# A change to a kernel

A Trainium2 kernel in raw Bass. Each change is traced through the code before it is run; then its result is given, and at the end why.

## The inputs

The reference program's inputs, by name, type and shape:

~~~text
x: float32 [64, 64, 128]
ctx_1024: float32 [64, 64, 128]
L0_attn_w_qkv: float32 [384, 128]
L0_attn_w_out: float32 [128, 128]
L0_xattn_q_w: float32 [128, 128]
L0_xattn_q_b: float32 [128]
L0_xattn_k_w: float32 [128, 128]
L0_xattn_k_b: float32 [128]
L0_xattn_v_w: float32 [128, 128]
L0_xattn_v_b: float32 [128]
L0_xattn_o_w: float32 [128, 128]
L0_xattn_o_b: float32 [128]
L0_ffn_router_w: float32 [128, 8]
L0_ffn_w1: float32 [8, 128, 128]
L0_ffn_w2: float32 [8, 128, 128]
L0_ffn_shared_gate_up: float32 [128, 256]
L0_ffn_shared_down: float32 [128, 128]
L0_ffn_shared_gate_w: float32 [128, 1]
~~~

## The kernel

This version passes the check below. Parts that the changes do not touch are left out, as marked.

~~~python
from contextlib import ExitStack
import numpy as np
import concourse.bass as bass
from concourse import mybir
ALU = mybir.AluOpType
ACT = mybir.ActivationFunctionType
F32 = mybir.dt.float32
F16 = mybir.dt.float16
BF16 = mybir.dt.bfloat16
AX_X = mybir.AxisListType.X
P = 128
D = 128
H, DH, S = 16, 8, 64
TOKENS = 64 * S
TILES = 4
G = TILES * P
NG = TOKENS // G
E = 8
PAIRS = H // 2
BANKS = 8
MASKED = -1.0e30
EPS = 1e-5
SCALE = float(DH) ** -0.5
W_SCALE = 256.0
INV_SCALE = 64.0
W_QA, W_KA, W_VA, W_QB, W_QBR, W_KB, W_KBR, W_VB = range(8)
W_1 = 8
W_UP = W_1 + E + 1
W_2 = W_UP + 1
SHARED = E - 1
W_OA = W_2 + E + 1
W_OB = W_OA + 4
NW = W_OB + 4
NW16 = W_UP + 1
ROUTER = 16
ROWS, BLOCKS = 16 * 3, 16 * 12
STACK = ROWS + BLOCKS
N_LOADS = 9
ZERO_FILLS = 5
def decoder_layer(nc, x, x_t, ctx_t, weights, router, row_consts, v_biases, biases, c_ident, c_masks,
                  c_den_ones, c_spread, c_own_head, out):
    ctx = ExitStack()
    with ctx:
        def sb(name, shape, dt=F32):
            return ctx.enter_context(nc.sbuf_tensor(name, shape, dt))
        def sem(name):
            return ctx.enter_context(nc.semaphore(name))
# ... lines 48 to 54 left out
        bias = sb("bias", [P, 4])
        bias_s = sb("bias_s", [P, 4])
        ident = sb("ident", [P, P])
        masks = sb("masks", [P, 4, S], BF16)
        den_ones = sb("den_ones", [P, 8, 32])
        spread = sb("spread", [P, 8, P], F16)
        own_head = sb("own_head", [P, P])
# ... lines 62 to 66 left out
        xn = sb("xn", [P, TILES, D])
        xt16, ct16 = sb("xt16", [P, 2, G], F16), sb("ct16", [P, 2, G], F16)
        split = {n: sb("split_" + n, [P, 2, G], F16) for n in ("qA", "kA", "qB", "kB")}
        q_rows = {a: sb("q_rows" + a, [P, 4, G], F16) for a in "AB"}
        k_rows = {a: sb("k_rows" + a, [P, 4, G], F16) for a in "AB"}
        q_block = {a: sb("q_block" + a, [P, 4, 4, G], F16) for a in "AB"}
        k_block = {a: sb("k_block" + a, [P, 4, 4, G], F16) for a in "AB"}
        v_block = {a: sb("v_block" + a, [P, TILES, PAIRS, 32]) for a in "AB"}
        neg_max = {a: sb("neg_max" + a, [P, TILES, H]) for a in "AB"}
        neg_max_t = {a: sb("neg_max_t" + a, [H, G], F16) for a in "AB"}
# ... lines 77 to 106 left out
        bank = [ctx.enter_context(nc.psum_tensor(f"bank{i}", [P, 512], F32)) for i in range(BANKS)]
        scratch = {a: nc.dram_tensor("split_" + a, [4, P, G], F16).ap() for a in "AB"}
        score_bank, t_bank = bank[0:2], bank[2:4]
        ctx_bank, y_bank, den_bank, side_bank = bank[4], bank[5], bank[6], bank[7]
        expert_bank = bank[4:6]
        def per_attention(name):
            return {a: sem(name + a) for a in "AB"}
        loaded, pool_const = sem("weights_loaded"), sem("pool_const")
        zeroed = per_attention("zeroed")
        carried = sem("waits_carried")
        warm_written = sem("warm_written")
        w_hi_ready, w_split = sem("w_hi_ready"), sem("w_split")
# ... lines 119 to 128 left out
        scores_stacked, t_stacked = per_attention("scores_stacked"), per_attention("t_stacked")
# ... lines 130 to 132 left out
        max_stacked = per_attention("max_stacked")
# ... lines 134 to 151 left out
        expert_written, expert_added = sem("expert_written"), sem("expert_added")
        def bank_of(e):
            return (e + 1) % 2 if e < 6 else e % 2
        block = ctx.enter_context(nc.Block())
        def steps(step, eng):
            step(0, a=True, b=False, c=False, d=False, nxt=True)
            step(1, a=True, b=True, c=False, d=False, nxt=True)
            step(2, a=True, b=True, c=True, d=False, nxt=True)
            with eng.Fori(3, NG - 1) as n:
                step(n, a=True, b=True, c=True, d=True, nxt=True)
            step(NG - 1, a=True, b=True, c=True, d=True, nxt=False)
            step(NG, a=False, b=True, c=True, d=True, nxt=False)
            step(NG + 1, a=False, b=False, c=True, d=True, nxt=False)
            step(NG + 2, a=False, b=False, c=False, d=True, nxt=False)
        @block.sync
        def _(sp):
# ... lines 168 to 170 left out
            def other_loads():
                sp.dma_start(w[:, W_QB:W_1], weights[:, W_QB:W_1]).then_inc(loaded, 16)
                sp.dma_start(w[:, W_OA:NW], weights[:, W_OA:NW]).then_inc(loaded, 16)
                for dst, src in ((rows3, row_consts), (v_bias, v_biases), (bias, biases), (masks, c_masks), (den_ones, c_den_ones),
                                 (spread, c_spread), (own_head, c_own_head)):
                    sp.dma_start(dst[:], src).then_inc(loaded, 16)
                sp.dma_start(ct[:], ctx_t[0]).then_inc(ct_in, 16)
                sp.dma_start(xn[:], x[0]).then_inc(xn_in, 16)
            def expert_loads():
                sp.dma_start(rw[:], router).then_inc(experts_in, 16)
                sp.dma_start(w[:, W_1:W_OA], weights[:, W_1:W_OA]).then_inc(experts_in, 16)
            def carry(n):
                if not isinstance(n, int):
                    sp.sem_inc(carried, 1)
            def stack_rows(a, part):
                base, order, rows, done = ((0, (0, 0, 1), q_rows, scores_stacked) if part == "q" else
                                           (2, (0, 1, 0), k_rows, t_stacked))
                for s, hl in enumerate(order):
                    src = scratch[a][base + hl].rearrange("(g r) t -> r g t", g=4)
                    sp.dma_start(rows[a][32 * s:32 * s + 32], src).then_inc(done[a], 16)
            def stack_blocks(a, part):
                base, order, blocks, done = ((0, (0, 0, 1), q_block, t_stacked) if part == "q" else
                                             (2, (0, 1, 0), k_block, scores_stacked))
                for s, hl in enumerate(order):
                    src = scratch[a][base + hl].rearrange("(g r) t -> r g t", g=4)
                    for r in range(4):
                        sp.dma_start(blocks[a][32 * s + 8 * r:32 * s + 8 * r + 8, :, r, :],
                                     src[8 * r:8 * r + 8]).then_inc(done[a], 16)
            def spill(a, part):
                base = 0 if part == "q" else 2
                sp.dma_start(scratch[a][base:base + 2].rearrange("s p t -> p s t"),
                             split[part + a][:]).then_inc(spilled[a], 16)
            def maxima(a):
                for r in range(4):
                    sp.dma_start(q_block[a][96 + r:97 + r, :, r, :],
                                 neg_max_t[a][4 * r:4 * r + 4]).then_inc(max_stacked[a], 16)
            def step(n, a, b, c, d, nxt):
                m = n - 1
                if a:
                    sp.wait_ge(max_t_ready["A"], n + 1)
                    carry(n)
                    maxima("A")
                if nxt:
                    sp.wait_ge(scores_stacked["A"], STACK * n + STACK)
                    carry(n)
                    sp.wait_ge(t_stacked["A"], STACK * n + STACK)
                    carry(n)
                    sp.wait_ge(split_ready["A"], 2 * n + 3)
                    carry(n)
# ... lines 220 to 245 left out
                if a:
                    sp.wait_ge(split_ready["B"], 2 * n + 1)
                    carry(n)
                    if b:
                        sp.wait_ge(scores_stacked["B"], STACK * n)
                        carry(n)
                        sp.wait_ge(t_stacked["B"], STACK * n)
                        carry(n)
                    spill("B", "k")
                    sp.wait_ge(spilled["B"], 32 * n + 16)
# ... lines 256 to 278 left out
            spill("A", "q")
            sp.wait_ge(split_ready["A"], 2)
            spill("A", "k")
            sp.wait_ge(zeroed["A"], ZERO_FILLS)
            sp.wait_ge(spilled["A"], 32)
            stack_rows("A", "q")
            stack_blocks("A", "k")
            sp.wait_ge(xt_split, 1)
            sp.dma_start(xt[:], x_t[1]).then_inc(xt_in, 16)
            expert_loads()
            stack_rows("A", "k")
            stack_blocks("A", "q")
            sp.wait_ge(zeroed["B"], ZERO_FILLS)
            sp.sem_inc(stored, 16)
            steps(step, sp)
            sp.wait_ge(xt_in, 16 * NG)
            sp.wait_ge(stored, 16 * NG + 16)
        @block.gpsimd
        def _(pool):
            pool.memset(v_block["A"][:], 0.0).then_inc(zeroed["A"], 1)
            pool.memset(q_block["A"][:], 0.0).then_inc(zeroed["A"], 1)
            pool.memset(half_neg[:], -0.5).then_inc(pool_const, 1)
            pool.memset(eps[:], EPS).then_inc(pool_const, 1)
            pool.memset(seg[:], 1.0).then_inc(pool_const, 1)
            pool.wait_ge(pool_const, 3)
            pool.memset(seg[:, :, 0:1], 0.0).then_inc(pool_const, 1)
            pool.memset(q_block["B"][:], 0.0).then_inc(zeroed["B"], 1)
            pool.memset(v_block["B"][:], 0.0).then_inc(zeroed["B"], 1)
            pool.wait_ge(xt_hi, 2)
            pool.tensor_tensor(xt16[:, 1, :], xt[:], xt16[:, 0, :], ALU.subtract).then_inc(xt_split, 1)
            def rope_sum_and_lo(n, part, k):
                pool.wait_ge(roped_ready, 4 * n + 2 * k)
                pool.tensor_tensor(rope_sum[:], roped[:, 0, :], roped[:, 1, :], ALU.add)\
                    .then_inc(rope_sum_ready, 1)
                pool.wait_ge(rope_sum_ready, 2 * n + k)
                pool.wait_ge(hi_ready["B"], 2 * n + k)
                pool.tensor_tensor(split[part + "B"][:, 1, :], rope_sum[:], split[part + "B"][:, 0, :],
                                   ALU.subtract).then_inc(split_ready["B"], 1)
            def inverse_root(n, j):
                pool.wait_ge(var_ready[j], 4 * n + 4)
                pool.tensor_tensor(veps[:], mean_var[:, :, 1], eps[:], ALU.add).then_inc(veps_ready[j], 1)
                pool.wait_ge(veps_ready[j], n + 1)
                pool.tensor_tensor(rstd[:], veps[:], half_neg[:], ALU.pow).then_inc(rstd_ready[j], 1)
            def bias_residual(n):
                pool.wait_ge(out_bias_ready, 1)
                pool.wait_ge(normed["A"], n + 1)
                pool.tensor_tensor(x1b[:], x1[:], out_bias[:].to_broadcast([P, TILES, D]), ALU.add)\
                    .then_inc(biased, 1)
            def step(n, a, b, c, d, nxt):
                m, k = n - 1, n - 2
                if a:
                    pool.wait_ge(ct_hi, n + 1)
                    pool.tensor_tensor(ct16[:, 1, :], ct[:], ct16[:, 0, :], ALU.subtract).then_inc(ct_split, 1)
                if not b and not c:
                    pool.wait_ge(loaded, 16 * N_LOADS)
                if d:
                    inverse_root(n - 3, "C")
                if a:
                    rope_sum_and_lo(n, "k", 1)
                    inverse_root(n, "A")
                    rope_sum_and_lo(n, "q", 2)
                if b:
                    inverse_root(m, "B")
                    pool.wait_ge(res_ready["B"], m + 1)
                if a:
                    bias_residual(n)
                if nxt:
                    pool.wait_ge(xt_hi, n + 3)
                    pool.tensor_tensor(xt16[:, 1, :], xt[:], xt16[:, 0, :], ALU.subtract).then_inc(xt_split, 1)
            steps(step, pool)
        @block.tensor
        def _(pe):
            def three_products(dst, weights16, slot, moving16):
                pe.matmul(dst, weights16[:, 0, slot, :], moving16[:, 0, :], start=True, stop=False)
                pe.matmul(dst, weights16[:, 0, slot, :], moving16[:, 1, :], start=False, stop=False)
                return pe.matmul(dst, weights16[:, 1, slot, :], moving16[:, 0, :], start=False, stop=True)
            def project(slot, moving):
                return three_products(side_bank[:, :], w16, slot, moving)
            def project_rows(dst, source16, moving16):
                width = moving16[0].shape[-1]
                for t in range(TILES):
                    tokens = slice(t * P, (t + 1) * P)
                    out = dst[:, t * width:(t + 1) * width]
                    pe.matmul(out, source16[:, 0, tokens], moving16[0], start=True, stop=False)
                    pe.matmul(out, source16[:, 0, tokens], moving16[1], start=False, stop=False)
                    mm = pe.matmul(out, source16[:, 1, tokens], moving16[0], start=False, stop=True)
                return mm
            def project_v(slot, source16):
                return project_rows(side_bank, source16, (w16[:, 0, slot, :], w16[:, 1, slot, :]))
            def turn(dst, source):
                for t in range(TILES):
                    mm = pe.transpose(dst[:, t * P:(t + 1) * P], source(t), ident[:])
                return mm
            def half_scores(dst, t, half, a, rows, blocks, mask):
                if a == "B":
                    pe.matmul(dst[:, :].rearrange("p (h k) -> p h k", k=S),
                              masks[:, 0:2, :].rearrange("p b q -> p (b q)"),
                              mask.unsqueeze(1).to_broadcast([P, 8, S]),
                              start=True, stop=False, skip_group_check=True)
                for gg in range(2):
                    g = 2 * half + gg
                    for b in range(2):
                        lo = t * P + 64 * b
                        mm = pe.matmul(dst[64 * b:64 * b + 64, gg * 256:gg * 256 + 256],
                                       rows[a][:, g, lo:lo + 64], blocks[a][:, g, :, lo:lo + 64],
                                       start=(a == "A"), stop=True, skip_group_check=True)
                return mm
            def scores(n, a, t):
                for half in range(2):
                    if t > 0:
                        pe.wait_ge(max_ready[a], 8 * n + 2 * t + half - 1)
                    half_scores(score_bank[half], t, half, a, q_rows, k_block, masks[:, 2, :])\
                        .then_inc(scores_written[a], 1)
            def turn_maxima(n, a):
                pe.wait_ge(max_ready[a], 8 * n + 8)
                for t in range(TILES):
                    mm = pe.transpose(side_bank[0:H, t * P:(t + 1) * P], neg_max[a][:, t, :], ident[:])
                mm.then_inc(max_turned[a], 1)
            def t_scores(n, a, t):
                if t == 0:
                    pe.wait_ge(max_stacked[a], 64 * n + 64)
                for half in range(2):
                    if t > 0:
                        pe.wait_ge(probs_ready[a], 8 * n + 2 * t + half - 1)
                    half_scores(t_bank[half], t, half, a, k_rows, q_block, masks[:, 3, :])\
                        .then_inc(t_written[a], 1)
            def context(n, a, t):
                for i in range(2):
                    pe.wait_ge(probs_ready[a], 8 * n + 2 * t + i + 1)
                    if t == 2 and i == 0:
                        pe.wait_ge(ctx_kept[a], 2 * n + 1)
                    pairs = range(4 * i, 4 * i + 4)
                    for p in pairs:
                        c, at = p % 4, (t % 2) * 256 + i * P
                        mo = pe.matmul(ctx_bank[32 * c:32 * c + 32, at:at + P], v_block[a][:, t, p, :],
                                       probs[:, t % 2, p * P:(p + 1) * P], start=True, stop=True,
                                       skip_group_check=True)
                    if t % 2 == 1 and i == 1:
                        mo.then_inc(ctx_written[a], 1)
                    for p in pairs:
                        c = p % 4
                        md = pe.matmul(den_bank[32 * c:32 * c + 32, 0:P], den_ones[:, 2 * t + i, :],
                                       probs[:, t % 2, p * P:(p + 1) * P], start=(t == 0 and i == 0),
                                       stop=(t == TILES - 1 and i == 1), skip_group_check=True)
                md.then_inc(probs_used[a], 1)
            def spread_sums(n, a, u):
                if u == 0:
                    pe.wait_ge(inv_ready[a], 2 * n + 2)
                else:
                    pe.wait_ge(ctx_n_ready[a], 2 * n + 1)
                for k in range(4):
                    for part in (inv_hi, inv_lo):
                        mm = pe.matmul(y_bank[:, k * P:(k + 1) * P], spread[:, 4 * u + k, :], part[:],
                                       start=(part is inv_hi), stop=(part is inv_lo))
                mm.then_inc(spread_written[a], 1)
            def out_project(n, a, slot):
                pe.wait_ge(ctx_s_ready[a], 2 * n + 2)
                for t in range(TILES):
                    for i in range(2):
                        for b in range(2):
                            mm = pe.matmul(y_bank[64 * b:64 * b + 64, t * P:(t + 1) * P],
                                           ctx_s[:, t, i, :], w[:, slot + 2 * i + b, :],
                                           start=(i == 0), stop=(i == 1), skip_group_check=True)
                mm.then_inc(y_written[a], 1)
            def expert(n, e):
                if e != SHARED:
# ... lines 445 to 460 left out
                for t in range(TILES):
                    mm = pe.matmul(out_bank[:, t * P:(t + 1) * P], source[:, t * P:(t + 1) * P],
                                   w[:, W_2 + e, :], start=True, stop=True)
                mm.then_inc(expert_written, 1)
            def hidden(n, e):
                if e >= 2:
                    pe.wait_ge(silu_ready, (E + 1) * n + e - 1)
                three_products(t_bank[e % 2][:, :], w16, W_1 + e, x2t16).then_inc(h_written, 1)
            def up(n):
                pe.wait_ge(silu_ready, (E + 1) * n + E)
                three_products(t_bank[1][:, :], w16, W_UP, x2t16).then_inc(up_written, 1)
            def step(n, a, b, c, d, nxt):
                m, k = n - 1, n - 2
# ... lines 474 to 479 left out
                    pe.wait_ge(v_placed["A"], 2 * n + 2)
                    turn_maxima(n, "A")
                if b:
                    pe.wait_ge(scores_stacked["B"], STACK * m + STACK)
                    if a:
                        pe.wait_ge(max_ready["A"], 8 * n + 8)
                    scores(m, "B", 0)
# ... lines 487 to 508 left out
                if a:
                    if c:
                        pe.wait_ge(silu_ready, (E + 1) * k + 6)
                    pe.wait_ge(t_stacked["A"], STACK * n + STACK)
                    t_scores(n, "A", 0)
                if b:
                    if nxt:
# ... lines 516 to 535 left out
                if b:
                    if a:
                        pe.wait_ge(probs_ready["A"], 8 * n + 8)
                    elif c:
                        pe.wait_ge(expert_added, (E + 1) * k + 6)
                    pe.wait_ge(t_stacked["B"], STACK * m + STACK)
                    t_scores(m, "B", 0)
                if a:
                    context(n, "A", 3)
# ... lines 545 to 559 left out
                if a:
                    spread_sums(n, "A", 1)
                if nxt:
                    pe.wait_ge(scores_stacked["A"], STACK * n + 2 * STACK)
                    if b:
                        pe.wait_ge(max_ready["B"], 8 * m + 8)
                    else:
# ... lines 567 to 622 left out
                if b:
                    pe.wait_ge(normed["B"], m + 1)
                    turn(t_bank[1], lambda t: x2[:, t, :]).then_inc(x_turned["B"], 1)
                if c:
                    expert(k, 8)
# ... lines 628 to 642 left out
            pe.wait_ge(split_ready["A"], 2)
            project_v(W_VA, xt16).then_inc(v_written["A"], 1)
            pe.wait_ge(v_placed["A"], 2)
            pe.wait_ge(zeroed["A"], ZERO_FILLS)
            pe.wait_ge(scores_stacked["A"], STACK)
            for t in range(TILES):
                scores(0, "A", t)
            turn_maxima(0, "A")
            pe.wait_ge(zeroed["B"], ZERO_FILLS)
            pe.wait_ge(loaded, 16 * N_LOADS)
            for i in range(2):
                mm = pe.matmul(y_bank[:, 0:D], v_bias[:, i, :], w[:, W_OB + 2 * i, :],
                               start=(i == 0), stop=(i == 1))
            mm.then_inc(v_bias_projected, 1)
            pe.wait_ge(w_split, 2)
            steps(step, pe)
        @block.scalar
        def _(act):
            def hi_part(part):
                act.activation(split[part + "A"][:, 0, :], side_bank[:, :], ACT.Copy, scale=1 / W_SCALE)\
                   .then_inc(hi_ready["A"], 1)
            def place_v(a):
                for b in range(2):
                    act.activation(v_block[a][64 * b:64 * b + 64, :, :, 16 * b:16 * b + 16],
                                   side_bank[64 * b:64 * b + 64, :].rearrange("p (t c d) -> p t c d",
                                                                              t=TILES, d=16),
                                   ACT.Copy, scale=1 / W_SCALE).then_inc(v_placed[a], 1)
            def maxima(a):
                act.copy(neg_max_t[a][:], side_bank[0:H, :]).then_inc(max_t_ready[a], 1)
            def exps(n, a, t):
                for half in range(2):
                    act.wait_ge(t_written[a], 8 * n + 2 * t + half + 1)
                    act.activation(probs[:, t % 2, half * 512:half * 512 + 512], t_bank[half][:, :],
                                   ACT.Exp, scale=SCALE).then_inc(probs_ready[a], 1)
            def keep_context(n, a, u):
                act.wait_ge(ctx_written[a], 2 * n + u + 1)
                act.copy(ctx_raw[a][:, 2 * u:2 * u + 2, :].rearrange("p t c -> p (t c)"), ctx_bank[:, :])\
                   .then_inc(ctx_kept[a], 1)
            def load_table(function, at):
                act.activation(warm[:, at:at + 1], half_neg[:, 0:1], function).then_inc(warm_written, 1)
            def silu(n, e):
                act.wait_ge(h_written, (E + 1) * n + e + 1)
                if e >= 2:
                    act.wait_ge(expert_written, (E + 1) * n + e - 1)
                act.activation(act_h[:, e % 2, :], t_bank[e % 2][:, :], ACT.Silu,
                               scale=1 / W_SCALE).then_inc(silu_ready, 1)
            def step(n, a, b, c, d, nxt):
# ... lines 690 to 714 left out
                    exps(n, "A", 0)
# ... lines 716 to 719 left out
                    exps(n, "A", 1)
                    act.wait_ge(probs_used["A"], 4 * n + 1)
                    exps(n, "A", 2)
                    keep_context(n, "A", 0)
                    act.wait_ge(probs_used["A"], 4 * n + 2)
                    exps(n, "A", 3)
# ... lines 726 to 728 left out
                    exps(m, "B", 0)
# ... lines 730 to 734 left out
                    exps(m, "B", 1)
                if b:
                    act.wait_ge(probs_used["B"], 4 * m + 1)
                    exps(m, "B", 2)
# ... lines 739 to 746 left out
                    exps(m, "B", 3)
# ... lines 748 to 768 left out
                if b:
                    act.wait_ge(x_turned["B"], m + 1)
                    act.copy(x2t16[:, 0, :], t_bank[1][:, :]).then_inc(x_hi["B"], 1)
                if b:
                    silu(m, 0)
# ... lines 774 to 779 left out
                    load_table(ACT.Silu, 3)
            def weight_hi(first, last):
                act.activation(w16[:, 0, first:last, :], w[:, first:last, :], ACT.Copy, scale=W_SCALE)\
                   .then_inc(w_hi_ready, 1)
# ... lines 784 to 787 left out
            hi_part("q")
            act.wait_ge(k_written["A"], 1)
            hi_part("k")
            act.wait_ge(zeroed["A"], ZERO_FILLS)
            act.wait_ge(v_written["A"], 1)
            place_v("A")
            act.wait_ge(loaded, 16 * N_LOADS)
# ... lines 795 to 804 left out
        def _(dve):
            def lo_part(part):
                buf = split[part + "A"]
                dve.scalar_tensor_tensor(out=buf[:, 1, :], in0=side_bank[:, :], scalar=1 / W_SCALE,
                                         in1=buf[:, 0, :], op0=ALU.mult, op1=ALU.subtract)\
                   .then_inc(split_ready["A"], 1)
            def rotate(s, col_b):
                dve.scalar_tensor_tensor(
                    out=roped[:, s, :].rearrange("p (b s) -> p b s", s=S),
                    in0=side_bank[:, :].rearrange("p (b s) -> p b s", s=S),
                    scalar=bias_s[:, col_b:col_b + 1],
                    in1=rows3[:, 1:2, S * s:S * s + S].to_broadcast([P, G // S, S]),
                    op0=ALU.add, op1=ALU.mult).then_inc(roped_ready, 1)
            def maxima(n, a, t):
                for half in range(2):
                    dve.wait_ge(scores_written[a], 8 * n + 2 * t + half + 1)
                    dve.tensor_reduce(
                        neg_max[a][:, t, :].rearrange("p (r g) -> p g r", r=4)[:, 2 * half:2 * half + 2, :],
                        score_bank[half][:, :].rearrange("p (g r k) -> p g r k", g=2, k=S),
                        AX_X, ALU.max, negate=True).then_inc(max_ready[a], 1)
            def inverse_sums(n, a):
                dve.wait_ge(probs_used[a], 4 * n + 4)
                dve.reciprocal(inv_den[:], den_bank[:, 0:P]).then_inc(inv_step[a], 1)
                dve.wait_ge(inv_step[a], 2 * n + 1)
                dve.tensor_tensor(inv_own[:], inv_den[:], own_head[:], ALU.mult).then_inc(inv_step[a], 1)
                dve.wait_ge(inv_step[a], 2 * n + 2)
                dve.tensor_copy(inv_hi[:], inv_own[:]).then_inc(inv_ready[a], 1)
                dve.wait_ge(inv_ready[a], 2 * n + 1)
                dve.tensor_tensor(inv_lo[:], inv_own[:], inv_hi[:], ALU.subtract).then_inc(inv_ready[a], 1)
            def normalise(n, a, u):
                tiles = slice(2 * u, 2 * u + 2)
                dve.wait_ge(ctx_kept[a], 2 * n + u + 1)
                dve.wait_ge(spread_written[a], 2 * n + u + 1)
                dve.tensor_tensor(ctx_n[:, tiles].rearrange("p t i r q -> p (t i r q)"), y_bank[:, :],
                                  ctx_raw[a][:, tiles, :].rearrange("p t c -> p (t c)"),
                                  ALU.mult).then_inc(ctx_n_ready[a], 1)
                dve.wait_ge(ctx_n_ready[a], 2 * n + u + 1)
                dve.tensor_tensor(ctx_s[:, tiles], ctx_n[:, tiles, :, 0, :], ctx_n[:, tiles, :, 1, :],
                                  ALU.add).then_inc(ctx_s_ready[a], 1)
            def statistics(n, j, source):
                for t in range(TILES):
                    dve.bn_stats(stats[:, t, :], source[:, t, :]).then_inc(stats_ready[j], 1)
                dve.wait_ge(stats_ready[j], 4 * n + 4)
                if not isinstance(n, int):
                    dve.sem_inc(carried, 1)
                for t in range(TILES):
                    dve.bn_aggr(mean_var[:, t, :], stats[:, t, :]).then_inc(var_ready[j], 1)
            def normed_rows(n, j, source, dst):
                dve.wait_ge(rstd_ready[j], n + 1)
                for t in range(TILES):
                    ins = dve.tensor_scalar(dst[:, t, :], source[:, t, :], mean_var[:, t, 0:1],
                                            rstd[:, t:t + 1], ALU.subtract, ALU.mult)
                ins.then_inc(normed[j], 1)
            def add_residual(n, j, residual):
                dve.wait_ge(y_written[j], n + 1)
                dve.tensor_tensor(res[:].rearrange("p t d -> p (t d)"), y_bank[:, :],
                                  residual[:].rearrange("p t d -> p (t d)"), ALU.add)\
                   .then_inc(res_ready[j], 1)
                dve.wait_ge(res_ready[j], n + 1)
                statistics(n, j, res)
            def bc(a):
                return a.to_broadcast([P, TILES, E])
            done = [0]
            def chain(n, ins):
                done[0] += 1
                ins.then_inc(router_step, 1)
                dve.wait_ge(router_step, ROUTER * n + done[0])
            def router_logits(n):
                done[0] = 0
                dve.wait_ge(logits_written, n + 1)
                chain(n, dve.tensor_scalar(logit[:].rearrange("p t e -> p (t e)"),
                                           den_bank[:, 0:TILES * (E + 1)], 1 / W_SCALE, None, ALU.mult))
                if not isinstance(n, int):
                    dve.sem_inc(carried, 1)
                for t in range(TILES):
                    last = dve.max(top[:, t, :], logit[:, t, 0:E])
                chain(n, last)
                lg, first = logit[:, :, 0:E], top[:, :, 0:1]
                dve.tensor_tensor(small[1][:], lg, bc(first), ALU.subtract).then_inc(logit_ready, 1)
# ... lines 884 to 904 left out
            def shared_hidden(n):
                dve.wait_ge(silu_ready, (E + 1) * n + SHARED + 1)
                dve.wait_ge(up_written, n + 1)
                dve.scalar_tensor_tensor(out=sh_h[:], in0=t_bank[1][:, :], scalar=1 / W_SCALE,
                                         in1=act_h[:, SHARED % 2, :], op0=ALU.mult, op1=ALU.mult)\
                   .then_inc(sh_ready, 1)
# ... lines 911 to 924 left out
            def step(n, a, b, c, d, nxt):
# ... lines 926 to 1008 left out
                if b:
                    router_gates(m)
            def weight_lo(first, last):
                dve.scalar_tensor_tensor(out=w16[:, 1, first:last, :], in0=w[:, first:last, :], scalar=W_SCALE,
                                         in1=w16[:, 0, first:last, :], op0=ALU.mult, op1=ALU.subtract)\
                   .then_inc(w_split, 1)
            def turned_lo(n, a, source, dst):
                dve.wait_ge(x_hi[a], n + 1)
                dve.tensor_tensor(dst[:, 1, :], source[:, :], dst[:, 0, :], ALU.subtract)\
                   .then_inc(xt_ready[a], 1)
            def fill_q_rows(a):
                dve.memset(q_rows[a][96:128], 0.0).then_inc(zeroed[a], 1)
            def fill_k_rows(a):
                dve.memset(k_rows[a][96:128], 1.0).then_inc(zeroed[a], 1)
            dve.memset(k_block["A"][:], 0.0).then_inc(zeroed["A"], 1)
            dve.wait_ge(w_hi_ready, 1)
            weight_lo(W_QA, W_QB)
# ... lines 1026 to 1030 left out
            fill_k_rows("A")
            dve.wait_ge(hi_ready["A"], 2)
            lo_part("k")
            dve.memset(k_block["B"][:], 0.0).then_inc(zeroed["B"], 1)
            fill_q_rows("B")
            fill_k_rows("B")
            dve.wait_ge(loaded, 16 * N_LOADS)
            dve.tensor_scalar(bias_s[:], bias[:], W_SCALE, None, ALU.mult).then_inc(bias_scaled, 1)
            dve.wait_ge(w_hi_ready, 2)
            weight_lo(W_QB, W_1)
            dve.wait_ge(pool_const, 4)
            for t in range(TILES):
                maxima(0, "A", t)
            dve.wait_ge(w_hi_ready, 4)
# ... lines 1045 to 1052 left out
def constants():
    half = DH // 2
# ... lines 1055 to 1057 left out
    rope = np.concatenate([np.tile(np.concatenate([cos, cos]), (H, 1)),
                           np.tile(np.concatenate([-sin, sin]), (H, 1))], axis=1)
    rope = rope / np.float32(W_SCALE)
    masks = np.zeros((P, 4, S), np.float32)
    masks[:S, 0] = masks[:S, 1] = np.eye(S)
    masks[:S, 2] = np.where(np.arange(S)[None, :] > np.arange(S)[:, None], MASKED, 0.0)
    masks[:S, 3] = np.where(np.arange(S)[:, None] > np.arange(S)[None, :], MASKED, 0.0)
    den_ones = np.zeros((P, TILES, 2, 2, TILES, 2, 2), np.float32)
    spread = np.zeros((4, 2, 16, TILES, 2, 4, 2, 2, DH), np.float16)
    own_head = np.zeros((4, 2, 16, 2, S), np.float32)
# ... lines 1068 to 1074 left out
                    for x in range(2):
                        spread[c, x, 4 * t + 2 * b + i, t, i, c, b, x] = 1.0 / INV_SCALE
    return dict(rope=rope, c_ident=np.eye(P, dtype=np.float32),
                c_masks=masks.astype(mybir.dt.np(BF16)), c_den_ones=den_ones.reshape(P, 8, 32),
                c_spread=spread.reshape(P, 8, P), c_own_head=own_head.reshape(P, P))
def kernel(**inputs):
    import concourse.bacc as bacc
    from concourse.bass_utils import run_bass_kernel_spmd
    a = {k: np.ascontiguousarray(v) for k, v in inputs.items()}
    x = a["x"].reshape(NG, TILES, P, D)
    group_t = lambda v: np.ascontiguousarray(v.reshape(NG, G, D).transpose(0, 2, 1))
    def swap_halves(m):
        return m.reshape(H, 2, DH // 2, -1)[:, ::-1].reshape(D, -1)
    def out_slices(m):
        rows = m.T.reshape(2, 4, 2, DH, D)
        slots = np.zeros((2, 2, 4, 2, 2, DH, D), m.dtype)
        for b in range(2):
            slots[:, b, :, b] = rows
        return slots.reshape(4, P, D)
    q_w, k_w, v_w = a["L0_xattn_q_w"], a["L0_xattn_k_w"], a["L0_xattn_v_w"]
    gate_up = a["L0_ffn_shared_gate_up"]
    slots = [a["L0_attn_w_qkv"][i * D:(i + 1) * D].T for i in range(3)]
    slots += [q_w.T, swap_halves(q_w).T, k_w.T, swap_halves(k_w).T, v_w.T]
    w_1, w_2 = a["L0_ffn_w1"], a["L0_ffn_w2"]
    slots += [*w_1[:SHARED], gate_up[:, :D], w_1[SHARED], gate_up[:, D:]]
    slots += [*w_2[:SHARED], a["L0_ffn_shared_down"], w_2[SHARED]]
    slots += [*out_slices(a["L0_attn_w_out"]), *out_slices(a["L0_xattn_o_w"])]
    consts = constants()
    q_b, k_b = a["L0_xattn_q_b"].reshape(D, 1), a["L0_xattn_k_b"].reshape(D, 1)
    row_consts = np.stack([np.broadcast_to(a["L0_xattn_o_b"], (P, D)), consts.pop("rope")], axis=1)
    v_b = np.zeros((4, 2, 2, DH, 2, P), np.float32)
    v_b[:, 0] = a["L0_xattn_v_b"].reshape(2, 4, 2, DH).transpose(1, 2, 3, 0)[..., None]
    arrays = dict(
        x=np.ascontiguousarray(x.transpose(0, 2, 1, 3)),
        x_t=np.concatenate([group_t(a["x"]), group_t(a["x"])[:1]]), ctx_t=group_t(a["ctx_1024"]),
        weights=np.ascontiguousarray(np.stack(slots, axis=1)),
        router=np.concatenate([a["L0_ffn_router_w"], a["L0_ffn_shared_gate_w"]], axis=1),
        row_consts=row_consts, v_biases=v_b.reshape(P, 2, P),
        biases=np.concatenate([q_b, swap_halves(q_b), k_b, swap_halves(k_b)], axis=1), **consts)
    nc = bacc.Bacc("TRN2", target_bir_lowering=False, num_devices=1)
    aps = {k: nc.dram_tensor("in_" + k, v.shape, mybir.dt.from_np(v.dtype), kind="ExternalInput").ap()
           for k, v in arrays.items()}
    out = nc.dram_tensor("out", (NG, P, TILES, D), F32, kind="ExternalOutput").ap()
    decoder_layer(nc, out=out, **aps)
    result = run_bass_kernel_spmd(nc, [{"in_" + k: v for k, v in arrays.items()}], core_ids=[0])
    got = result.results[0]["out"]
    return np.ascontiguousarray(got.transpose(0, 2, 1, 3)).reshape(S, S, D)
~~~

## The check

Each version is built for the chip and then run in the instruction-level simulator with its race detector on. The run must end, and the outputs must be finite and agree with the reference within bounds. A version can fail by a data race, a semaphore race, a deadlock, NaN or inf, wrong values, a read of memory that it has not written, or a refusal by the build. The simulator fills memory that was never written with NaN and refuses most reads of bytes that still belong to an earlier tile.

## Change 1, to the kernel above

~~~diff
--- before.py
+++ after.py
@@ -18,10 +18,10 @@
 E = 8
 PAIRS = H // 2
 BANKS = 8
-MASKED = -1.0e30
 EPS = 1e-5
 SCALE = float(DH) ** -0.5
 W_SCALE = 256.0
+MASK_ROOT = 32768.0
 INV_SCALE = 64.0
 W_QA, W_KA, W_VA, W_QB, W_QBR, W_KB, W_KBR, W_VB = range(8)
 W_1 = 8
@@ -33,10 +33,10 @@
 NW = W_OB + 4
 NW16 = W_UP + 1
 ROUTER = 16
-ROWS, BLOCKS = 16 * 3, 16 * 12
-STACK = ROWS + BLOCKS
+STACK = {"A": 16 * 3 + 16 * 12, "B": 16 * 3 + 16 * 6}
+MAXIMA = {"A": 16 * 4, "B": 16 * 2}
 N_LOADS = 9
-ZERO_FILLS = 5
+ZERO_FILLS = {"A": 5, "B": 8}
 def decoder_layer(nc, x, x_t, ctx_t, weights, router, row_consts, v_biases, biases, c_ident, c_masks,
                   c_den_ones, c_spread, c_own_head, out):
     ctx = ExitStack()
@@ -55,7 +55,7 @@
         bias = sb("bias", [P, 4])
         bias_s = sb("bias_s", [P, 4])
         ident = sb("ident", [P, P])
-        masks = sb("masks", [P, 4, S], BF16)
+        masks = sb("masks", [S, 3, S], F16)
         den_ones = sb("den_ones", [P, 8, 32])
         spread = sb("spread", [P, 8, P], F16)
         own_head = sb("own_head", [P, P])
@@ -67,10 +67,11 @@
         xn = sb("xn", [P, TILES, D])
         xt16, ct16 = sb("xt16", [P, 2, G], F16), sb("ct16", [P, 2, G], F16)
         split = {n: sb("split_" + n, [P, 2, G], F16) for n in ("qA", "kA", "qB", "kB")}
-        q_rows = {a: sb("q_rows" + a, [P, 4, G], F16) for a in "AB"}
-        k_rows = {a: sb("k_rows" + a, [P, 4, G], F16) for a in "AB"}
-        q_block = {a: sb("q_block" + a, [P, 4, 4, G], F16) for a in "AB"}
-        k_block = {a: sb("k_block" + a, [P, 4, 4, G], F16) for a in "AB"}
+        heads_in = {"A": 4, "B": 2}
+        q_rows = {a: sb("q_rows" + a, [P, H // r, G], F16) for a, r in heads_in.items()}
+        k_rows = {a: sb("k_rows" + a, [P, H // r, G], F16) for a, r in heads_in.items()}
+        q_block = {a: sb("q_block" + a, [P, H // r, r, G], F16) for a, r in heads_in.items()}
+        k_block = {a: sb("k_block" + a, [P, H // r, r, G], F16) for a, r in heads_in.items()}
         v_block = {a: sb("v_block" + a, [P, TILES, PAIRS, 32]) for a in "AB"}
         neg_max = {a: sb("neg_max" + a, [P, TILES, H]) for a in "AB"}
         neg_max_t = {a: sb("neg_max_t" + a, [H, G], F16) for a in "AB"}
@@ -112,7 +113,7 @@
         def per_attention(name):
             return {a: sem(name + a) for a in "AB"}
         loaded, pool_const = sem("weights_loaded"), sem("pool_const")
-        zeroed = per_attention("zeroed")
+        zeroed, q_block_clear = per_attention("zeroed"), sem("q_block_clear")
         carried = sem("waits_carried")
         warm_written = sem("warm_written")
         w_hi_ready, w_split = sem("w_hi_ready"), sem("w_split")
@@ -152,6 +153,9 @@
         expert_written, expert_added = sem("expert_written"), sem("expert_added")
         def bank_of(e):
             return (e + 1) % 2 if e < 6 else e % 2
+        def place_masks(dve, rows, kind):
+            dve.tensor_copy(rows, masks[:, kind:kind + 1, :].to_broadcast([S, rows.shape[1], S]))\
+               .then_inc(zeroed["B"], 1)
         block = ctx.enter_context(nc.Block())
         def steps(step, eng):
             step(0, a=True, b=False, c=False, d=False, nxt=True)
@@ -185,25 +189,31 @@
             def stack_rows(a, part):
                 base, order, rows, done = ((0, (0, 0, 1), q_rows, scores_stacked) if part == "q" else
                                            (2, (0, 1, 0), k_rows, t_stacked))
+                first, height = (0, 32) if a == "A" else (S, 16)
                 for s, hl in enumerate(order):
-                    src = scratch[a][base + hl].rearrange("(g r) t -> r g t", g=4)
-                    sp.dma_start(rows[a][32 * s:32 * s + 32], src).then_inc(done[a], 16)
+                    src = scratch[a][base + hl].rearrange("(g r) t -> r g t", r=height)
+                    at = first + height * s
+                    sp.dma_start(rows[a][at:at + height], src).then_inc(done[a], 16)
             def stack_blocks(a, part):
                 base, order, blocks, done = ((0, (0, 0, 1), q_block, t_stacked) if part == "q" else
                                              (2, (0, 1, 0), k_block, scores_stacked))
+                first, height = (0, 32) if a == "A" else (S, 16)
                 for s, hl in enumerate(order):
-                    src = scratch[a][base + hl].rearrange("(g r) t -> r g t", g=4)
-                    for r in range(4):
-                        sp.dma_start(blocks[a][32 * s + 8 * r:32 * s + 8 * r + 8, :, r, :],
-                                     src[8 * r:8 * r + 8]).then_inc(done[a], 16)
+                    src = scratch[a][base + hl].rearrange("(g r) t -> r g t", r=height)
+                    for r in range(heads_in[a]):
+                        at = first + height * s + DH * r
+                        sp.dma_start(blocks[a][at:at + DH, :, r, :],
+                                     src[DH * r:DH * r + DH]).then_inc(done[a], 16)
             def spill(a, part):
                 base = 0 if part == "q" else 2
                 sp.dma_start(scratch[a][base:base + 2].rearrange("s p t -> p s t"),
                              split[part + a][:]).then_inc(spilled[a], 16)
             def maxima(a):
-                for r in range(4):
-                    sp.dma_start(q_block[a][96 + r:97 + r, :, r, :],
-                                 neg_max_t[a][4 * r:4 * r + 4]).then_inc(max_stacked[a], 16)
+                n_r, first = heads_in[a], 96 if a == "A" else 112
+                n_g = H // n_r
+                for r in range(n_r):
+                    sp.dma_start(q_block[a][first + r:first + r + 1, :, r, :],
+                                 neg_max_t[a][n_g * r:n_g * r + n_g]).then_inc(max_stacked[a], 16)
             def step(n, a, b, c, d, nxt):
                 m = n - 1
                 if a:
@@ -211,9 +221,9 @@
                     carry(n)
                     maxima("A")
                 if nxt:
-                    sp.wait_ge(scores_stacked["A"], STACK * n + STACK)
-                    carry(n)
-                    sp.wait_ge(t_stacked["A"], STACK * n + STACK)
+                    sp.wait_ge(scores_stacked["A"], STACK["A"] * (n + 1))
+                    carry(n)
+                    sp.wait_ge(t_stacked["A"], STACK["A"] * (n + 1))
                     carry(n)
                     sp.wait_ge(split_ready["A"], 2 * n + 3)
                     carry(n)
@@ -247,9 +257,9 @@
                     sp.wait_ge(split_ready["B"], 2 * n + 1)
                     carry(n)
                     if b:
-                        sp.wait_ge(scores_stacked["B"], STACK * n)
+                        sp.wait_ge(scores_stacked["B"], STACK["B"] * n)
                         carry(n)
-                        sp.wait_ge(t_stacked["B"], STACK * n)
+                        sp.wait_ge(t_stacked["B"], STACK["B"] * n)
                         carry(n)
                     spill("B", "k")
                     sp.wait_ge(spilled["B"], 32 * n + 16)
@@ -279,7 +289,7 @@
             spill("A", "q")
             sp.wait_ge(split_ready["A"], 2)
             spill("A", "k")
-            sp.wait_ge(zeroed["A"], ZERO_FILLS)
+            sp.wait_ge(zeroed["A"], ZERO_FILLS["A"])
             sp.wait_ge(spilled["A"], 32)
             stack_rows("A", "q")
             stack_blocks("A", "k")
@@ -288,7 +298,7 @@
             expert_loads()
             stack_rows("A", "k")
             stack_blocks("A", "q")
-            sp.wait_ge(zeroed["B"], ZERO_FILLS)
+            sp.wait_ge(zeroed["B"], ZERO_FILLS["B"])
             sp.sem_inc(stored, 16)
             steps(step, sp)
             sp.wait_ge(xt_in, 16 * NG)
@@ -302,7 +312,7 @@
             pool.memset(seg[:], 1.0).then_inc(pool_const, 1)
             pool.wait_ge(pool_const, 3)
             pool.memset(seg[:, :, 0:1], 0.0).then_inc(pool_const, 1)
-            pool.memset(q_block["B"][:], 0.0).then_inc(zeroed["B"], 1)
+            pool.memset(q_block["B"][:], 0.0).then_inc(q_block_clear, 1)
             pool.memset(v_block["B"][:], 0.0).then_inc(zeroed["B"], 1)
             pool.wait_ge(xt_hi, 2)
             pool.tensor_tensor(xt16[:, 1, :], xt[:], xt16[:, 0, :], ALU.subtract).then_inc(xt_split, 1)
@@ -369,25 +379,21 @@
                 for t in range(TILES):
                     mm = pe.transpose(dst[:, t * P:(t + 1) * P], source(t), ident[:])
                 return mm
-            def half_scores(dst, t, half, a, rows, blocks, mask):
-                if a == "B":
-                    pe.matmul(dst[:, :].rearrange("p (h k) -> p h k", k=S),
-                              masks[:, 0:2, :].rearrange("p b q -> p (b q)"),
-                              mask.unsqueeze(1).to_broadcast([P, 8, S]),
-                              start=True, stop=False, skip_group_check=True)
-                for gg in range(2):
-                    g = 2 * half + gg
+            def half_scores(dst, t, half, a, rows, blocks):
+                n_g, width = H // heads_in[a] // 2, heads_in[a] * S
+                for gg in range(n_g):
+                    g = n_g * half + gg
                     for b in range(2):
                         lo = t * P + 64 * b
-                        mm = pe.matmul(dst[64 * b:64 * b + 64, gg * 256:gg * 256 + 256],
+                        mm = pe.matmul(dst[64 * b:64 * b + 64, gg * width:gg * width + width],
                                        rows[a][:, g, lo:lo + 64], blocks[a][:, g, :, lo:lo + 64],
-                                       start=(a == "A"), stop=True, skip_group_check=True)
+                                       start=True, stop=True, skip_group_check=True)
                 return mm
             def scores(n, a, t):
                 for half in range(2):
                     if t > 0:
                         pe.wait_ge(max_ready[a], 8 * n + 2 * t + half - 1)
-                    half_scores(score_bank[half], t, half, a, q_rows, k_block, masks[:, 2, :])\
+                    half_scores(score_bank[half], t, half, a, q_rows, k_block)\
                         .then_inc(scores_written[a], 1)
             def turn_maxima(n, a):
                 pe.wait_ge(max_ready[a], 8 * n + 8)
@@ -396,11 +402,11 @@
                 mm.then_inc(max_turned[a], 1)
             def t_scores(n, a, t):
                 if t == 0:
-                    pe.wait_ge(max_stacked[a], 64 * n + 64)
+                    pe.wait_ge(max_stacked[a], MAXIMA[a] * (n + 1))
                 for half in range(2):
                     if t > 0:
                         pe.wait_ge(probs_ready[a], 8 * n + 2 * t + half - 1)
-                    half_scores(t_bank[half], t, half, a, k_rows, q_block, masks[:, 3, :])\
+                    half_scores(t_bank[half], t, half, a, k_rows, q_block)\
                         .then_inc(t_written[a], 1)
             def context(n, a, t):
                 for i in range(2):
@@ -480,7 +486,7 @@
                     pe.wait_ge(v_placed["A"], 2 * n + 2)
                     turn_maxima(n, "A")
                 if b:
-                    pe.wait_ge(scores_stacked["B"], STACK * m + STACK)
+                    pe.wait_ge(scores_stacked["B"], STACK["B"] * (m + 1))
                     if a:
                         pe.wait_ge(max_ready["A"], 8 * n + 8)
                     scores(m, "B", 0)
@@ -509,7 +515,7 @@
                 if a:
                     if c:
                         pe.wait_ge(silu_ready, (E + 1) * k + 6)
-                    pe.wait_ge(t_stacked["A"], STACK * n + STACK)
+                    pe.wait_ge(t_stacked["A"], STACK["A"] * (n + 1))
                     t_scores(n, "A", 0)
                 if b:
                     if nxt:
@@ -538,7 +544,7 @@
                         pe.wait_ge(probs_ready["A"], 8 * n + 8)
                     elif c:
                         pe.wait_ge(expert_added, (E + 1) * k + 6)
-                    pe.wait_ge(t_stacked["B"], STACK * m + STACK)
+                    pe.wait_ge(t_stacked["B"], STACK["B"] * (m + 1))
                     t_scores(m, "B", 0)
                 if a:
                     context(n, "A", 3)
@@ -560,7 +566,7 @@
                 if a:
                     spread_sums(n, "A", 1)
                 if nxt:
-                    pe.wait_ge(scores_stacked["A"], STACK * n + 2 * STACK)
+                    pe.wait_ge(scores_stacked["A"], STACK["A"] * (n + 2))
                     if b:
                         pe.wait_ge(max_ready["B"], 8 * m + 8)
                     else:
@@ -643,12 +649,12 @@
             pe.wait_ge(split_ready["A"], 2)
             project_v(W_VA, xt16).then_inc(v_written["A"], 1)
             pe.wait_ge(v_placed["A"], 2)
-            pe.wait_ge(zeroed["A"], ZERO_FILLS)
-            pe.wait_ge(scores_stacked["A"], STACK)
+            pe.wait_ge(zeroed["A"], ZERO_FILLS["A"])
+            pe.wait_ge(scores_stacked["A"], STACK["A"])
             for t in range(TILES):
                 scores(0, "A", t)
             turn_maxima(0, "A")
-            pe.wait_ge(zeroed["B"], ZERO_FILLS)
+            pe.wait_ge(zeroed["B"], ZERO_FILLS["B"])
             pe.wait_ge(loaded, 16 * N_LOADS)
             for i in range(2):
                 mm = pe.matmul(y_bank[:, 0:D], v_bias[:, i, :], w[:, W_OB + 2 * i, :],
@@ -788,7 +794,7 @@
             hi_part("q")
             act.wait_ge(k_written["A"], 1)
             hi_part("k")
-            act.wait_ge(zeroed["A"], ZERO_FILLS)
+            act.wait_ge(zeroed["A"], ZERO_FILLS["A"])
             act.wait_ge(v_written["A"], 1)
             place_v("A")
             act.wait_ge(loaded, 16 * N_LOADS)
@@ -818,9 +824,11 @@
             def maxima(n, a, t):
                 for half in range(2):
                     dve.wait_ge(scores_written[a], 8 * n + 2 * t + half + 1)
+                    n_r = heads_in[a]
+                    n_g = H // n_r // 2
                     dve.tensor_reduce(
-                        neg_max[a][:, t, :].rearrange("p (r g) -> p g r", r=4)[:, 2 * half:2 * half + 2, :],
-                        score_bank[half][:, :].rearrange("p (g r k) -> p g r k", g=2, k=S),
+                        neg_max[a][:, t, :].rearrange("p (r g) -> p g r", r=n_r)[:, n_g * half:n_g * half + n_g, :],
+                        score_bank[half][:, :].rearrange("p (g r k) -> p g r k", g=n_g, k=S),
                         AX_X, ALU.max, negate=True).then_inc(max_ready[a], 1)
             def inverse_sums(n, a):
                 dve.wait_ge(probs_used[a], 4 * n + 4)
@@ -1031,13 +1039,18 @@
             fill_k_rows("A")
             dve.wait_ge(hi_ready["A"], 2)
             lo_part("k")
-            dve.memset(k_block["B"][:], 0.0).then_inc(zeroed["B"], 1)
+            dve.memset(k_block["B"][S:P], 0.0).then_inc(zeroed["B"], 1)
             fill_q_rows("B")
             fill_k_rows("B")
             dve.wait_ge(loaded, 16 * N_LOADS)
             dve.tensor_scalar(bias_s[:], bias[:], W_SCALE, None, ALU.mult).then_inc(bias_scaled, 1)
             dve.wait_ge(w_hi_ready, 2)
             weight_lo(W_QB, W_1)
+            place_masks(dve, q_rows["B"][0:S].rearrange("p c (b s) -> p (c b) s", s=S), 0)
+            place_masks(dve, k_block["B"][0:S].rearrange("p c x (b s) -> p (c x b) s", s=S), 1)
+            place_masks(dve, k_rows["B"][0:S].rearrange("p c (b s) -> p (c b) s", s=S), 0)
+            dve.wait_ge(q_block_clear, 1)
+            place_masks(dve, q_block["B"][0:S].rearrange("p c x (b s) -> p (c x b) s", s=S), 2)
             dve.wait_ge(pool_const, 4)
             for t in range(TILES):
                 maxima(0, "A", t)
@@ -1058,10 +1071,8 @@
     rope = np.concatenate([np.tile(np.concatenate([cos, cos]), (H, 1)),
                            np.tile(np.concatenate([-sin, sin]), (H, 1))], axis=1)
     rope = rope / np.float32(W_SCALE)
-    masks = np.zeros((P, 4, S), np.float32)
-    masks[:S, 0] = masks[:S, 1] = np.eye(S)
-    masks[:S, 2] = np.where(np.arange(S)[None, :] > np.arange(S)[:, None], MASKED, 0.0)
-    masks[:S, 3] = np.where(np.arange(S)[:, None] > np.arange(S)[None, :], MASKED, 0.0)
+    later = np.arange(S)[None, :] > np.arange(S)[:, None]
+    masks = np.stack([np.eye(S), -1.0 * later, -1.0 * later.T], axis=1).astype(np.float16) * np.float16(MASK_ROOT)
     den_ones = np.zeros((P, TILES, 2, 2, TILES, 2, 2), np.float32)
     spread = np.zeros((4, 2, 16, TILES, 2, 4, 2, 2, DH), np.float16)
     own_head = np.zeros((4, 2, 16, 2, S), np.float32)
@@ -1075,7 +1086,7 @@
                     for x in range(2):
                         spread[c, x, 4 * t + 2 * b + i, t, i, c, b, x] = 1.0 / INV_SCALE
     return dict(rope=rope, c_ident=np.eye(P, dtype=np.float32),
-                c_masks=masks.astype(mybir.dt.np(BF16)), c_den_ones=den_ones.reshape(P, 8, 32),
+                c_masks=masks, c_den_ones=den_ones.reshape(P, 8, 32),
                 c_spread=spread.reshape(P, 8, P), c_own_head=own_head.reshape(P, P))
 def kernel(**inputs):
     import concourse.bacc as bacc
~~~

### Trace

1. Hunks in order.
- Constants: `MASKED` goes and `MASK_ROOT = 32768.0` comes. `STACK` is a dict, A 48+192=240 and B 48+96=144. `MAXIMA` is A 64, B 32. `ZERO_FILLS` is A 5, B 8.
- Buffers: `masks` becomes [64,3,64] F16. B's `q_rows`/`k_rows` become [128,8,512]; B's blocks become [128,8,2,512].
- New semaphore `q_block_clear` and helper `place_masks`, which increments `zeroed["B"]`.
- Sync: `stack_rows`, `stack_blocks`, `maxima` and the wait counts.
- Pool: the memset of `q_block["B"]` now signals `q_block_clear`.
- PE: the mask matmul goes, `half_scores` is general in heads per group, and the counts change.
- ACT: dict lookup only.
- Vector: the reduce views, a memset of `k_block["B"][S:P]`, four mask copies.
- Host: masks built as fp16.

2. Do the stacking counts agree? For B, `stack_rows` issues 3 DMAs, 48. `stack_blocks` issues 3*2=6, 96. `scores_stacked["B"]` takes q rows plus k blocks, 144 per group; `t_stacked["B"]` takes k rows plus q blocks, 144. PE waits `STACK["B"] * (m + 1)`: 144 at m=0, 288 at m=1, 144*NG at the last. For the spill at n=1 Sync waits 144, which is all of group 0. A gives 3+12=15 DMAs, 240, and `STACK["A"] * (n + 2)` equals the former expression. Every group waits for its full total. `maxima("B")` issues 2 DMAs, 32, matching `MAXIMA["B"]`.

3. Does `zeroed["B"]` reach 8? Increments: Pool `v_block` 1; Vector `k_block`, `fill_q_rows`, `fill_k_rows` 3; `place_masks` 4. The total is 8, and the Pool clear of `q_block` is no longer counted there. Both waiters ask for all 8, so no subset from another engine can satisfy them. A keeps Pool 2, `k_block` 1, fills 2: 5.

4. Can the Pool memset race the mask copy into `q_block["B"]`? The memset covers all partitions, the copy 0-63. Vector executes `dve.wait_ge(q_block_clear, 1)` first, and the increment sits on the memset itself. The Trainium skill's GPSIMD page says completion means the writes have landed on all eight cores. Sync's later DMAs into the upper partitions wait for 8, which includes this copy, hence the clear. Ordered.

5. Could the extra waits form a cycle? The Pool memset precedes Pool's wait on `xt_hi`; its only earlier wait is `pool_const` at 3, from its own memsets. Vector's mask copies follow `w_hi_ready` at 2, and `maxima(0, "A", t)` already stood behind that wait. Sync now reaches `steps` only after the copies, but its first wait there is `max_t_ready["A"]` at 1, which needs `turn_maxima(0, "A")`, hence Vector maxima after the copies anyway. PE's wait for zeroed B comes after A's scores and turn; Vector meets the copies before A's maxima without needing PE at that point. The left-out ACT lines produce `w_hi_ready`; Sync's step work could not have preceded Vector's passing of it before either. No new cycle shows.

6. Who writes each partition of the B operands?
- `q_rows`: 0-63 identity copy; DMAs with at = 64, 80, 96, height 16, cover 64-111; 112-127 hold the 0.0 fill of `[96:128]`. The fill also touches 96-111, but Sync waits 8 before the DMA.
- `k_rows`: same, with 1.0 in 112-127.
- `k_block`: 0-63 copy; 64-127 memset; DMAs at 64+16s+8r, 8 high, last end 96+8+8=112.
- `q_block`: whole clear, copy in 0-63, DMAs to 111, maxima in 112 and 113.
Nothing is read unwritten. The off-head parts of 64-111 and rows 114-127 stay zero in `q_block`. The copies and Vector's own fills use disjoint partitions, so a same-engine overlap does not arise.

7. Are the mask copy shapes and source legal? `q_rows["B"][0:S]` views as [64, 8*8, 64] and `k_block` as [64, 8*2*8, 64]. Source `masks[:, kind:kind+1, :]` broadcasts to the same shape. All are SBUF fp16 starting at partition 0. `dve.wait_ge(loaded, 16 * N_LOADS)` precedes, with the number of loads unchanged. The host stack along axis 1 gives [64,3,64] fp16, matching the tile.

8. Is the mask algebra right? For scores, out[q,key] sums 32768*eye[p,q] times -32768*later[p,key], giving -2^30 where key > q. For transposed scores kind 2 is `later.T`, so [key,q] is masked where key > q. These are the former patterns. Each factor 32768 is below fp16's 65504, and the sum is formed in fp32 PSUM. Unmasked entries add products equal to zero, so scores keep their value; every query has its diagonal key, so the max is real. Exp of about -3.8e8 (times `SCALE`) goes to zero; the Trainium skill describes saturation results for out-of-range inputs. No inf is formed.

9. Does dropping the mask matmul break accumulation? Each B matmul is now start=True, stop=True on its own 64 x 128 area. The second clears bits over the bank, but the PSUM page states that data stays, and no later matmul adds to the first. Four groups of width 128 fill 512 columns, exactly one bank.

10. Does head order hold? B: n_g=4, g=4*half+gg, head 2g+r at column gg*128+r*64, so local head 2gg+r. A: local head 4gg+r at gg*256+r*64. Both place local head h at 64h, which `context` relies on. The rearrange with r=16 gives g=8 and rows 16g+r, matching heads 2g and 2g+1.

11. Do the maxima land right? The reduce reads [p,4,2,64] and writes [p,4,2] at index 8r+g, g in 0-3 then 4-7. After the turn, `neg_max_t[8r:8r+8]` holds groups 0-7 of r and goes to `q_block[112+r, :, r, :]`, [1,8,512], against `k_rows` of 1.0. Each head gets its own max. In the scores direction `q_rows` 112-127 are 0. The waits in `t_scores` use 32*(m+1).

12. Space: B rows grow 4096 bytes each, 8192 in all; blocks stay 16384 bytes; `masks` shrinks 128. The printed buffers plus recognisable left-out ones lie near 200 KiB of about 208, but the total cannot be formed because lines 48-54, 62-66 and 77-106 are left out.

13. Loop expressions: `STACK["B"] * (m + 1)` multiplies an int by an offset loop value, as `8 * m + 8` already does with m = n - 1. Hidden lines of `step` could hold another `max_stacked` count; none is shown.

14. Weighing: the riskiest access is the mask copy into `q_block["B"]` over Pool's memset, closed by `dve.wait_ge(q_block_clear, 1)` and the count of 8. Counts, coverage, head order and mask signs agree. The remaining doubts are SBUF space and unseen waits. The forecast is a pass.

Verdict before the run: it passes the check (chance of passing: 86 in 100).

### Result

The version passed the check. It also gave the right result on a Trainium2 chip.

## Why change 1 passed

A near version failed with a data race:

~~~text
RaceCondition: Serialization hazard (Pool instruction with Q7 core 4 writing SBUF partitions 64-79 then Pool instruction with Q7 core 0 writing SBUF partitions 64-79): the earlier instruction is Pool instruction #10 and engine Pool is only synchronized with Pool instructions through #9 when the current instruction issues; two Q7 cores both reading, or both writing, the same 16 SBUF partitions at the same time can corrupt data and hang the Pool engine (seen on trn2 hardware). Make the Pool engine wait for the earlier instruction's completion before it issues the current one.
Earlier instruction:
[cut]
~~~

From that version to this one (the hunks that bear on the fault; 4 others are left out):

~~~diff
--- before.py
+++ after.py
@@ -114,5 +114,5 @@
             return {a: sem(name + a) for a in "AB"}
         loaded, pool_const = sem("weights_loaded"), sem("pool_const")
-        zeroed = per_attention("zeroed")
+        zeroed, q_block_clear = per_attention("zeroed"), sem("q_block_clear")
         carried = sem("waits_carried")
         warm_written = sem("warm_written")
@@ -313,5 +313,5 @@
             pool.wait_ge(pool_const, 3)
             pool.memset(seg[:, :, 0:1], 0.0).then_inc(pool_const, 1)
-            pool.memset(q_block["B"][S:P], 0.0).then_inc(zeroed["B"], 1)
+            pool.memset(q_block["B"][:], 0.0).then_inc(q_block_clear, 1)
             pool.memset(v_block["B"][:], 0.0).then_inc(zeroed["B"], 1)
             pool.wait_ge(xt_hi, 2)
@@ -1051,4 +1049,7 @@
             place_masks(dve, q_rows["B"][0:S].rearrange("p c (b s) -> p (c b) s", s=S), 0)
             place_masks(dve, k_block["B"][0:S].rearrange("p c x (b s) -> p (c x b) s", s=S), 1)
+            place_masks(dve, k_rows["B"][0:S].rearrange("p c (b s) -> p (c b) s", s=S), 0)
+            dve.wait_ge(q_block_clear, 1)
+            place_masks(dve, q_block["B"][0:S].rearrange("p c x (b s) -> p (c x b) s", s=S), 2)
             dve.wait_ge(pool_const, 4)
             for t in range(TILES):
~~~

The place that could most easily have broken is the Pool clear of `q_block["B"]`. Rows 0-63 are now filled by a Vector copy, so clearing only the upper half looks natural.

The near version did that with `pool.memset(q_block["B"][S:P], 0.0)`, which starts at partition 64. Cores are counted from the operand's start, so core 0 writes partitions 64-79. The message names that access as the later one. The earlier one has core 4 on 64-79, which means an operand starting at 0. It is likely `pool.memset(seg[:, :, 0:1], 0.0)`, the instruction just before: `pool.wait_ge(pool_const, 3)` covers the memsets before it, and no Pool wait for it stands before the next memset. The text that would name it is cut.

The deciding rule comes from the message: two Q7 cores must not write the same 16 partitions without a wait on completion. This version writes `pool.memset(q_block["B"][:], 0.0)`. The printed Pool compute operands all start at 0, so each core keeps its own 16 partitions from one instruction to the next. The kernel before the change used the same full memset and was protected alike.

Clearing everything overlaps the mask rows. `.then_inc(q_block_clear, 1)` with `dve.wait_ge(q_block_clear, 1)` orders the Vector copy after it. Dropping that wait was not run.

The trace in hindsight. Step 4 decided it for memory order: it found the full memset under the mask copy and closed it with the `q_block_clear` wait. It did not compare the memset with its neighbours on Pool, where only the start at partition 0 keeps the cores on their own partitions, so one real risk was left unexamined. Step 5 rested on left-out ACT lines for `w_hi_ready`. Step 12's "near 200 KiB" was a guess. Step 13 left hidden `step` lines open. The passing run settles that the build has space for the buffers and that the unseen waits do not block this version.

To carry over. When a change narrows or moves the partition range of a Pool memset or copy, compare its start partition with the unsynchronised Pool instructions before and after it. Where the two share 16 SBUF partitions, a different start puts another Q7 core on them, and if both instructions write them, or both read them, that needs a completion wait or an explicit drain.
